# A change to a kernel

A Trainium2 kernel in raw Bass. Each change is traced through the code before it is run; then its result is given, and at the end why.

## The inputs

From the reference program:

~~~python
kernel_name = 'mk_conv_seq_d2_conv_nhwc768_r4_cd877f'
~~~

The reference program's inputs, by name, type and shape:

~~~text
x: float32 [8, 16, 16, 192]
L0_conv_qkv_w: float32 [192, 576]
L0_conv_qkv_b: float32 [576]
L0_conv_proj_w: float32 [192, 192]
L0_conv_proj_b: float32 [192]
L0_conv_rel_pos_h: float32 [27, 16]
L0_conv_rel_pos_w: float32 [27, 16]
L0_conv_norm1_w: float32 [192]
L0_conv_norm1_b: float32 [192]
L0_conv_norm2_w: float32 [192]
L0_conv_norm2_b: float32 [192]
L0_conv_fc1_w: float32 [192, 768]
L0_conv_fc1_b: float32 [768]
L0_conv_fc2_w: float32 [768, 192]
L0_conv_fc2_b: float32 [192]
L1_conv_wq: float32 [192, 576]
L1_conv_bq: float32 [576]
L1_conv_wk: float32 [192, 576]
L1_conv_bk: float32 [576]
L1_conv_wv: float32 [192, 576]
L1_conv_bv: float32 [576]
L1_conv_rel_pos_0: float32 [31, 48]
L1_conv_rel_pos_1: float32 [31, 48]
L1_conv_wo: float32 [576, 192]
L1_conv_bo: float32 [192]
L1_conv_ln1_scale: float32 [192]
L1_conv_ln1_offset: float32 [192]
L1_conv_ln2_scale: float32 [192]
L1_conv_ln2_offset: float32 [192]
L1_conv_w1: float32 [192, 768]
L1_conv_b1: float32 [768]
L1_conv_w2: float32 [768, 192]
L1_conv_b2: float32 [192]
~~~

## The kernel

This version passes the check below. Parts that the changes do not touch are left out, as marked.

~~~python
from contextlib import ExitStack
import numpy as np
import concourse.bass as bass
from concourse import mybir
F32 = mybir.dt.float32
F32R = mybir.dt.float32r
ALU = mybir.AluOpType
ACT = mybir.ActivationFunctionType
AX = mybir.AxisListType
P = 128
B, H, W, C = 8, 16, 16, 192
T = H * W
NT = T // P
CH = C // 2
MLP = 4 * C
NM = MLP // P
EPS = 1e-5
HEADS = 12
WS = 14
D0 = C // HEADS
D1 = 48
GH0 = CH // D0
NPAIR = HEADS // 2
N0 = WS * WS
HT0 = N0 // 2
NREM = T - N0
EDGE = H - WS
# ... lines 28 to 34 stand in the diff
            for q in range(3) for s, j in ((0, 0), (0, 1), (1, 0), (0, 2), (0, 3), (1, 1))]
class Img:
    def __init__(self, pair, par):
        self.pair, self.par = pair, par
    def at(self, per, k):
        return self.pair * (2 * per) + (self.par * per + k)
    def counts(self, per, k):
        value = self.at(per, k)
        return not isinstance(value, int) or value > 0
    def index0(self):
        return isinstance(self.pair, int) and self.pair == 0 and self.par == 0
# ... lines 46 to 70 left out
def build(nc, a, out):
    with ExitStack() as ctx:
# ... lines 73 to 79 left out
        def sem(name):
            return ctx.enter_context(nc.semaphore(name))
        bank = [ctx.enter_context(nc.psum_tensor(f"bank{i}", [P, 512], F32)) for i in range(8)]
        S_BANK, PT_BANK, O_BANK, G_BANK = bank[0:3], bank[3:5], bank[5], bank[6:8]
        Y_BANK = O_BANK
        x_all = sb("x_all", [P, B * NT, C])
        x_view = a["x"].rearrange("b (t r) w c -> (r w) (b t) c", t=NT)
        out_view = out.rearrange("b (t r) w c -> (r w) (b t) c", t=NT)
        ident = sb("ident", [P, P])
        early_sizes = {"KP0": HEADS * N0, "QR0_0": HEADS * RPAD, "QR0_1": HEADS * RPAD, "KR0_0": HEADS * NREM,
                       "KR0_1": HEADS * NREM, "V0_0": 2 * HEADS * 32, "V0_1": 2 * HEADS * 32,
                       "VR0_0": HEADS * 32, "VR0_1": HEADS * 32,
                       "relw_h0": WS * GH0 * WS, "relw_w0": WS * GH0 * WS}
        early = lent("early", [P, sum(early_sizes.values())])
        late_shapes = {"fc1_0": (CH, 2, MLP), "fc1_1": (CH, 2, MLP),
                       "wq1": (CH, 2, HEADS * D1), "wk1": (CH, 2, HEADS * D1), "wv1": (CH, 2, HEADS * D1)}
        high = {name: sb(f"{name}_high", list(shape), F32R) for name, shape in late_shapes.items()}
        relw1 = [sb("relw_h1", [CH, H, 2, H]), sb("relw_w1", [CH, W, 2, W])]
# ... lines 98 to 103 left out
        wqkv0 = sb("wqkv0", [CH, 2, 3 * C])
        wproj0 = sb("wproj0", [P, 3, C])
        fc1w, fc1_low = zip(*(whole_and_low(f"fc1w{l}", [CH, 2, MLP]) for l in range(2)))
        fc2w = [sb(f"fc2w{l}", [P, NM, C]) for l in range(2)]
        wq1, wq1_low = whole_and_low("wq1", [CH, 2, HEADS * D1])
        wk1, wk1_low = whole_and_low("wk1", [CH, 2, HEADS * D1])
        wv1, wv1_low = whole_and_low("wv1", [CH, 2, HEADS * D1])
        wo1 = sb("wo1", [P, NPAIR, C])
        lnw = [sb(f"lnw{i}", [CH, 2]) for i in range(4)]
        lnb = [sb(f"lnb{i}", [CH, 2]) for i in range(4)]
        qb0 = sb("qb0", [CH, 2])
        kb0 = sb("kb0", [CH, 2])
        kpad0 = sb("kpad0", [D0, HEADS])
# ... lines 117 to 119 left out
        vb0 = sb("vb0", [P, 3])
        vb1 = sb("vb1", [P, NPAIR])
        obias = [sb(f"obias{l}", [P, C]) for l in range(2)]
        fc2b = [sb(f"fc2b{l}", [P, C]) for l in range(2)]
        flip = sb("flip", [31, 31])
        flip27 = sb("flip27", [27, 27])
        reltab = [sb("reltab_h0", [CH, 27]), sb("reltab_w0", [CH, 27]),
                  sb("reltab_h1", [CH, 31]), sb("reltab_w1", [CH, 31])]
        blk0 = sb("blk0", [CH, GH0])
        blk1 = sb("blk1", [CH, 2])
        relw = [carve(CH, "relw_h0", WS, GH0, WS), carve(CH, "relw_w0", WS, GH0, WS)] + relw1
# ... lines 131 to 136 left out
        lnst = sb("lnst", [P, NT, 6])
        lnag = sb("lnag", [P, NT, 2])
        lnve = sb("lnve", [P, NT])
        lnrs = sb("lnrs", [P, NT])
        mhalf = sb("mhalf", [P, NT])
        xhat = sb("xhat", [P, NT, C])
# ... lines 143 to 145 left out
        xbias = sb("xbias", [P, NT, C])
        Q1 = [sb(f"Q_{i}", [K1ROWS, HEADS, T]) for i in range(2)]
        K1 = [sb(f"K_{i}", [K1ROWS, HEADS, T]) for i in range(2)]
        Q0, K0 = Q1, K1
        dense = [sb("dense_q", [CH, NPAIR, T]), sb("dense_k", [CH, NPAIR, T])]
        rel_dense = sb("rel_dense", [P, 3, T])
        QR0 = [carve(K1ROWS, f"QR0_{i}", HEADS, RPAD) for i in range(2)]
        KR0 = [carve(K1ROWS, f"KR0_{i}", HEADS, NREM) for i in range(2)]
        KP0 = carve(K1ROWS, "KP0", HEADS, N0)
        xr0 = sb("xr0", [CH, 2, NREM])
        xm0 = rel_dense[0:CH].rearrange("p g t -> p (g t)")[:, 0:2 * N0].rearrange("p (c t) -> p c t", c=2)
        V0 = [carve(HT0, f"V0_{i}", 2, HEADS, 32) for i in range(2)]
        VR0 = [carve(NREM, f"VR0_{i}", HEADS, 32) for i in range(2)]
        area = sb("area", [P, 2 * NT * HEADS * 64 + (8 + NPAIR) * T])
        PTm0 = area[0:HT0, 0:HEADS * 2 * N0].rearrange("p (h k q) -> p h k q", h=HEADS, k=2)
        hT = [area[:, i * NM * T:(i + 1) * NM * T].rearrange("p (m t) -> p m t", m=NM) for i in range(2)]
        V1 = [area[:, i * 1536:(i + 1) * 1536].rearrange("p (t h d) -> p t h d", t=NT, h=HEADS) for i in range(2)]
        PT1 = area[:, 3072:3072 + 8 * T].rearrange("p (b k q) -> p b k q", b=4, k=2)
        AO1 = area[:, 3072 + 8 * T:3072 + (8 + NPAIR) * T].rearrange("p (q t) -> p q t", q=NPAIR)
        PTr0 = area[0:NREM, HEADS * 2 * N0:HEADS * 2 * N0 + NPAIR * P].rearrange("p (h q) -> p h q", h=NPAIR)
        AO0 = area[:, HEADS * 2 * N0 + NPAIR * P:HEADS * 2 * N0 + NPAIR * P + 3 * T].rearrange("p (q t) -> p q t", q=3)
        relnat = []
        for i, (n, rep, d) in enumerate(((27, GH0, D0), (27, GH0, D0), (31, 2, D1), (31, 2, D1))):
            relnat.append(area[0:n, (16 + i) * P:(16 + i) * P + rep * d].rearrange("r (h d) -> r h d", d=d))
        nmax = sb("nmax", [P, 3, 2])
        esum = sb("esum", [P, 3, 2])
        rsum = sb("rsum", [P, 3, 2])
        Pb = [sb(f"Pb{i}", [P, 2, T]) for i in range(3)]
        ld_x0 = sem("ld_x0")
        ld_x = sem("ld_x")
        ld_norm = sem("ld_norm")
        ld_first = sem("ld_first")
        ld_w = sem("ld_w")
# ... lines 179 to 186 stand in the diff
        relw_h0_done = sem("relw_h0_done")
        relw_w0_done = sem("relw_w0_done")
        relw_done = sem("relw_done")
        kpad_done = sem("kpad_done")
        obias_done = sem("obias_done")
        w1_high = sem("w1_high")
        w1_low = sem("w1_low")
        out_done = sem("out_done")
        xdone = [sem(f"xdone{i}") for i in range(4)]
        def col(v, n, off=0, p=CH):
            return v[off:off + p * n].rearrange("(c p) -> p c", p=p)
        def bcast(v, n=P):
            return v.partition_broadcast(n)
        def norm_loads(i, w_, b_):
            return [(lnw[i][:], col(a[w_], 2)), (lnb[i][:], col(a[b_], 2))]
        def table_loads(i, name):
            r_, rep, d = relnat[i].shape
# ... lines 204 to 213 stand in the diff
        rest += [(obias[0][:], bcast(a["L0_conv_proj_b"])), (obias[1][:], bcast(a["L1_conv_bo"]))]
        later = [(fc1w[0][:], a["L0_conv_fc1_w"].rearrange("(c p) n -> p c n", p=CH)),
                 (fc2w[0][:], a["L0_conv_fc2_w"].rearrange("(m p) n -> p m n", p=P)),
                 (wq1[:], a["L1_conv_wq"].rearrange("(c p) n -> p c n", p=CH)),
                 (wk1[:], a["L1_conv_wk"].rearrange("(c p) n -> p c n", p=CH)),
                 (wv1[:], a["L1_conv_wv"].rearrange("(c p) n -> p c n", p=CH)),
                 (fc1w[1][:], a["L1_conv_w1"].rearrange("(c p) n -> p c n", p=CH)),
                 (fc2w[1][:], a["L1_conv_w2"].rearrange("(m p) n -> p m n", p=P)),
                 (qb1[:], col(a["L1_conv_bq"], NPAIR)), (kb1[:], col(a["L1_conv_bk"], NPAIR)),
                 (fc1b[0][:], col(a["L0_conv_fc1_b"], NM, p=P)), (fc1b[1][:], col(a["L1_conv_b1"], NM, p=P)),
# ... lines 224 to 227 left out
        late = []
        for j in range(4):
            late.append((wproj0[32 * j:32 * j + D0, :, :],
                         a["L0_conv_proj_w"].rearrange("(q j d) n -> j d q n", j=4, d=D0)[j]))
            late.append((vb0[32 * j:32 * j + D0, :], qkvb[2 * C:].rearrange("(q j d) -> j d q", j=4, d=D0)[j]))
        for j in range(2):
            late.append((wo1[64 * j:64 * j + D1, :, :],
                         a["L1_conv_wo"].rearrange("(q j d) n -> j d q n", j=2, d=D1)[j]))
# ... lines 236 to 247 stand in the diff
        class Norm:
            def __init__(self, l, x_before):
                self.l, self.x_before = l, x_before
                self.stats = sem(f"ln_stats{l}")
                self.eps = sem(f"ln_eps{l}")
                self.rstd = sem(f"ln_rstd{l}")
                self.xhat = sem(f"ln_xhat{l}")
            def dve_stats(self, eng, n):
                s, v = self.x_before(n)
                eng.wait_ge(s, v)
                for t in range(NT):
                    nc.vector.bn_stats(lnst[:, t, :], self.x(n, t)).then_inc(self.stats, 1)
                eng.wait_ge(self.stats, n.at(2 * NT, NT))
                land(eng, "dve")
                for t in range(NT):
                    nc.vector.bn_aggr(lnag[:, t, :], lnst[:, t, :]).then_inc(self.stats, 1)
            def x(self, n, t):
                return x_all[:, bass.ds(n.at(NT, t), 1), :].rearrange("p a c -> p (a c)")
            def pool_rstd(self, eng, n):
                eng.wait_ge(self.stats, n.at(2 * NT, 2 * NT))
# ... lines 268 to 271 left out
            def dve_xhat(self, eng, n, transposed, per, k):
# ... lines 273 to 275 left out
                for t in range(NT):
                    nc.vector.tensor_scalar(xhat[:, t, :], self.x(n, t), lnag[:, t, 0:1], lnrs[:, t:t + 1],
                                            ALU.subtract, ALU.mult).then_inc(self.xhat, 1)
        class Mlp:
            def __init__(self, l, func, x_sem, done, last):
                self.l, self.func, self.done, self.last = l, func, done, last
                self.norm = Norm(2 * l + 1, lambda n: (x_sem, n.at(1, 1)))
# ... lines 283 to 302 left out
            def pe_norm(self, eng, n):
                for c in range(2):
                    if n.counts(2, 0):
                        eng.wait_ge(self.xn[c], n.at(2, 0))
                    for t in range(NT):
                        eng.wait_ge(self.norm.xhat, n.at(NT, t + 1))
                        mm = nc.tensor.transpose(G_BANK[c][0:CH, t * P:(t + 1) * P],
                                                 xhat[:, t, c * CH:(c + 1) * CH], ident[:])
                    mm.then_inc(self.xt[c], 1)
            def act_norm(self, eng, n):
# ... lines 313 to 315 left out
                for dst in (xnT, xnH):
                    nc.scalar.activation(dst[:, 0, :], G_BANK[0][0:CH, 0:T], ACT.Identity,
                                         scale=lnw[2 * self.l + 1][:, 0:1], bias=lnb[2 * self.l + 1][:, 0:1])\
                      .then_inc(self.xn[0], 1)
            def dve_norm(self, eng, n):
# ... lines 321 to 323 left out
                for dst in (xnT, xnH):
                    nc.vector.tensor_scalar(dst[:, 1, :], G_BANK[1][0:CH, 0:T], lnw[2 * self.l + 1][:, 1:2],
# ... lines 326 to 349 left out
            def pe_down(self, eng, n):
# ... lines 351 to 354 left out
                for t in range(NT):
                    for m in range(NM):
                        mm = nc.tensor.matmul(ybank[:, t * C:(t + 1) * C], hT[n.parity][:, m, t * P:(t + 1) * P],
                                              fc2w[self.l][:, m, :], start=(m == 0), stop=(m == NM - 1))
                mm.then_inc(self.y, 1)
            def pool_back(self, eng, n):
                s, v = self.norm.x_before(n)
# ... lines 362 to 364 left out
                nc.gpsimd.tensor_tensor(xbias[:], x_all[:, bass.ds(n.at(NT, 0), NT), :],
                                        fc2b[self.l][:].unsqueeze(1).broadcast_to([P, NT, C]),
# ... lines 367 to 374 left out
            def start(self, eng, which, attention, part):
                if which == "pe":
                    for b in range(2):
                        eng.wait_ge(attention.g_out[b], B * attention.G_OUTS[b])
# ... lines 379 to 391 left out
            def run(self, eng, which, between=None, following=None):
# ... lines 393 to 453 left out
        class Attention:
            def __init__(self, l, x_before, done, units, pv_after):
# ... lines 456 to 477 left out
                self.g_out = [sem(s + "g0out"), sem(s + "g1out")]
                self.scat = sem(s + "scatter")
                self.relscat = sem(s + "relscat")
# ... lines 481 to 527 left out
            def g_free(self, eng, n, b, outs_before):
                if n.counts(self.G_OUTS[b], outs_before):
                    eng.wait_ge(self.g_out[b], n.at(self.G_OUTS[b], outs_before))
            def pe_transpose_x(self, eng, n):
                for c in range(2):
                    self.g_free(eng, n, c, 0)
                    for t in range(NT):
                        eng.wait_ge(self.norm.xhat, n.at(NT, t + 1))
# ... lines 536 to 538 left out
            def act_xn(self, eng, n):
# ... lines 540 to 543 left out
                nc.scalar.activation(xnT[:, 0, :], G_BANK[0][0:CH, 0:T], ACT.Identity,
                                     scale=lnw[2 * self.l][:, 0:1], bias=lnb[2 * self.l][:, 0:1]).then_inc(self.g_out[0], 1)
            def dve_xn(self, eng, n):
# ... lines 547 to 550 left out
                nc.vector.tensor_scalar(xnT[:, 1, :], G_BANK[1][0:CH, 0:T], lnw[2 * self.l][:, 1:2],
                                        lnb[2 * self.l][:, 1:2], ALU.mult, ALU.add).then_inc(self.g_out[1], 1)
            def xn_ready(self, eng, n):
                for b in range(2):
                    eng.wait_ge(self.g_out[b], n.at(self.G_OUTS[b], 1))
# ... lines 556 to 569 left out
            def dve_back(self, eng, n):
                eng.wait_ge(self.y, n.at(1, 1))
                eng.wait_ge(self.xb, n.at(1, 1))
                nc.vector.tensor_tensor(x_all[:, bass.ds(n.at(NT, 0), NT), :],
                                        Y_BANK[:, 0:NT * C].rearrange("p (t c) -> p t c", t=NT), xbias[:],
                                        ALU.add).then_inc(self.done, 1)
            def run(self, eng, which, meanwhile=None, between={}, started=False, before_v=None, following=None):
                fronts = {"pe": self.pe_fronts, "act": self.act_fronts, "dve": self.dve_fronts}[which]
                slot = {"pe": self.pe_slot, "act": self.act_slot, "dve": self.dve_slot}[which]
                for k in sorted(fronts):
# ... lines 580 to 585 left out
                    if k in between:
                        between[k](eng)
# ... lines 588 to 599 left out
                def step(n, has_prev, has_next):
# ... lines 601 to 604 left out
                    for u in range(self.NU):
                        slot(eng, n, u, has_prev, ahead)
                        if not has_next:
                            for part in {"pe": {5: ("transpose",)}, "act": {6: ("xn",)},
                                         "dve": {3: ("stats",), 4: ("xhat",), 6: ("xn",)}}[which].get(u, ()):
                                following(eng, part)
# ... lines 611 to 662 left out
            def run_pool(self, eng, following, started=False, before_front=None, after_front=None):
                def front(n):
                    self.norm.pool_rstd(eng, n)
                    self.pool_front(eng, n)
                if not started:
                    self.norm.pool_rstd(eng, Img(0, 0))
# ... lines 669 to 673 left out
                def step(n, has_prev, has_next):
                    if has_next:
                        front(n.next())
                    else:
                        following(eng)
                    self.pool_xbias(eng, n)
                image_loop(eng, step)
        class Attention0(Attention):
# ... lines 682 to 687 left out
            def tiles(self, u):
                return [(P, N0, N0)] * 2 if self.units[u][0] == "main" else [(P, NREM + N0, NREM)]
            def emit_scores(self, eng, n, u):
                kind, h = self.units[u]
                p = n.parity
                if u == 0:
# ... lines 694 to 710 stand in the diff
                pb, ptb = Pb[u % 3], PT_BANK[u % 2]
                if kind == "main":
                    for kc in range(2):
                        for t in range(2):
                            mm = nc.tensor.transpose(ptb[0:HT0, kc * T + t * P:kc * T + (t + 1) * P],
                                                     pb[:, t, kc * HT0:(kc + 1) * HT0], ident[:])
                    return mm
                return nc.tensor.transpose(ptb[0:NREM, 0:P], pb[:, 0, 0:NREM], ident[:])
            def pt_views(self, u):
                kind, h = self.units[u]
                if kind == "main":
                    return (PTm0[:, h, :, :].rearrange("p k (r c) -> p k r c", c=WS),
                            PT_BANK[u % 2][0:HT0, :].rearrange("p (k r c) -> p k r c", k=2, c=W)[:, :, 0:WS, 0:WS])
                return PTr0[:, h, :], PT_BANK[u % 2][0:NREM, 0:P]
            def pt_free(self, u):
                return 3, u // 6 - 2
            def pe_values(self, eng, n, q):
# ... lines 728 to 736 left out
                for kc in range(2):
                    for j in range(4):
                        nc.tensor.matmul(O_BANK[32 * j:32 * j + 32, 0:N0], V0[p][:, kc, 4 * q + j, :],
                                         PTm0[:, 4 * q + j, kc, :], start=(kc == 0), stop=(kc == 1))
                for j in range(4):
                    mm = nc.tensor.matmul(O_BANK[32 * j:32 * j + 32, N0:T], VR0[p][:, 4 * q + j, :],
                                          PTr0[:, 2 * q + j // 2, RPAD * (j % 2):RPAD * (j % 2) + NREM],
                                          start=True, stop=True)
                mm.then_inc(self.pv, 1)
            def ao_view(self, q):
                return AO0[:, q, :].rearrange("p (r c) -> p r c", c=W)
            def act_ao(self, eng, n, q):
# ... lines 749 to 752 left out
                e = EDGE * WS
                parts = ((ao[:, 0:WS, WS:W], N0, e), (ao[:, WS:H, 0:WS], N0 + e, e),
                         (ao[:, WS:H, WS:W], N0 + 2 * e, EDGE * EDGE))
                for dst, at, k in parts:
                    nc.scalar.copy(dst, O_BANK[:, at:at + k].rearrange("p (r c) -> p r c", c=dst.shape[2]))\
                      .then_inc(self.ao[0], 1)
            def dve_ao(self, eng, n, q):
# ... lines 760 to 763 left out
                nc.vector.tensor_copy(self.ao_view(q)[:, 0:WS, 0:WS],
                                      O_BANK[:, 0:N0].rearrange("p (r c) -> p r c", c=WS)).then_inc(self.ao[1], 1)
            def pe_back(self, eng, n):
# ... lines 767 to 770 left out
                for t in range(NT):
                    for q in range(3):
                        mm = nc.tensor.matmul(Y_BANK[:, t * C:(t + 1) * C], AO0[:, q, t * P:(t + 1) * P],
                                              wproj0[:, q, :], start=(q == 0), stop=(q == 2))
                mm.then_inc(self.y, 1)
            def xn_views(self, c):
                return (xm0[:, c, :].rearrange("p (r c) -> p r c", c=WS),
                        G_BANK[c][0:CH, 0:T].rearrange("p (r c) -> p r c", c=W)[:, 0:WS, 0:WS])
# ... lines 779 to 794 left out
            def pe_qk(self, eng, n, g):
                self.xn_ready(eng, n)
                for b in range(2):
                    self.g_free(eng, n, b, 1 + g)
                    for c in range(2):
                        mm = nc.tensor.matmul(G_BANK[b][0:CH, 0:T], wqkv0[:, c, b * C + g * CH:b * C + (g + 1) * CH],
                                              xnT[:, c, :], start=(c == 0), stop=(c == 1))
                    mm.then_inc(self.g_rdy[b], 1)
            def act_q(self, eng, n, g):
                eng.wait_ge(self.g_rdy[0], n.at(6, 2 + g))
                if g == 0:
                    if n.counts(16 * 2 * GH0, 0):
                        eng.wait_ge(self.scat, n.at(16 * 2 * GH0, 0))
                    if n.counts(6, 0):
                        eng.wait_ge(self.g_rdy[0], n.at(6, 0))
                nc.scalar.activation(self.qd[:, g, :], G_BANK[0][0:CH, 0:T], ACT.Identity,
                                     bias=qb0[:, g:g + 1]).then_inc(self.g_out[0], 1)
            def dve_k(self, eng, n, g):
                eng.wait_ge(self.g_rdy[1], n.at(5, 2 + g))
                if g == 0:
                    if n.counts(16 * 2 * GH0, 0):
                        eng.wait_ge(self.scat, n.at(16 * 2 * GH0, 0))
                nc.vector.tensor_scalar(self.kd[:, g, :], G_BANK[1][0:CH, 0:T], kb0[:, g:g + 1], D0 ** -0.5,
                                        ALU.add, ALU.mult).then_inc(self.g_out[1], 1)
            def pe_v(self, eng, n):
                for t in range(2):
                    self.g_free(eng, n, t, 4)
                    for c in range(2):
                        eng.wait_ge(self.xmain[c], n.at(1, 1))
                        mm = nc.tensor.matmul(G_BANK[t][0:HT0, 0:C], xm0[:, c, t * HT0:(t + 1) * HT0],
                                              wqkv0[:, c, 2 * C:3 * C], start=(c == 0), stop=(c == 1))
# ... lines 826 to 828 left out
                for c in range(2):
                    mm = nc.tensor.matmul(G_BANK[0][0:NREM, 0:C], xr0[:, c, :], wqkv0[:, c, 2 * C:3 * C],
                                          start=(c == 0), stop=(c == 1))
                mm.then_inc(self.g_rdy[0], 1)
            def act_v(self, eng, n):
# ... lines 834 to 836 left out
                nc.scalar.copy(V0[n.parity][:, 0, :, 0:D0], G_BANK[0][0:HT0, 0:C].rearrange("p (h d) -> p h d", d=D0))\
                  .then_inc(self.g_out[0], 1)
                eng.wait_ge(self.g_rdy[0], n.at(6, 6))
                nc.scalar.copy(VR0[n.parity][:, :, 0:D0], G_BANK[0][0:NREM, 0:C].rearrange("p (h d) -> p h d", d=D0))\
                  .then_inc(self.g_out[0], 1)
            def dve_v(self, eng, n):
# ... lines 843 to 845 left out
                nc.vector.tensor_copy(V0[n.parity][:, 1, :, 0:D0],
                                      G_BANK[1][0:HT0, 0:C].rearrange("p (h d) -> p h d", d=D0))\
                  .then_inc(self.g_out[1], 1)
            def pe_rel(self, eng, n, b):
                eng.wait_ge(self.g_out[0], n.at(6, 3))
                if isinstance(n.pair, int) and n.pair == 0:
                    eng.wait_ge(relw_h0_done, WS)
                    eng.wait_ge(relw_w0_done, WS)
                self.g_free(eng, n, b, 3)
                lines = G_BANK[b][0:GH0 * WS, :].rearrange("p (i x) -> p i x", i=H)
                qv = self.qd[:, :, :].rearrange("k g (r c) -> k r g c" if b else "k g (r c) -> k c g r", c=W)
                for i in range(WS):
                    mm = nc.tensor.matmul(lines[:, i:H:WS, :], relw[1 - b][:, i, :, :].rearrange("k h w -> k (h w)"),
                                          qv[:, i:H:WS, :, :], start=True, stop=True)
                mm.then_inc(self.g_rdy[b], 1)
            def dve_rel(self, eng, n):
                eng.wait_ge(self.g_rdy[1], n.at(5, 4))
                if n.counts(16 * 2 * GH0, 0):
                    eng.wait_ge(self.relscat, n.at(16 * 2 * GH0, 0))
                m = GH0 * WS
                nc.vector.tensor_copy(self.reld[0].rearrange("p g (r c) -> p g r c", c=W),
                                      G_BANK[1][0:m, :].rearrange("p (r g c) -> p g r c", g=2, c=W)).then_inc(self.g_out[1], 1)
            def act_rel(self, eng, n):
                eng.wait_ge(self.g_rdy[0], n.at(6, 4))
                if n.counts(16 * 2 * GH0, 0):
                    eng.wait_ge(self.relscat, n.at(16 * 2 * GH0, 0))
# ... lines 872 to 877 stand in the diff
                    eng.wait_ge(self.g_out[0], n.at(6, 3))
                    land(eng, "sp")
                    eng.wait_ge(self.g_out[1], n.at(5, 3))
                    land(eng, "sp")
                    if n.counts(self.NU, -self.NU):
                        eng.wait_ge(self.s_rdy, n.at(self.NU, -self.NU))
                    land(eng, "sp")
                    if n.counts(6, -6):
                        eng.wait_ge(self.gath, n.at(6, -6))
                    land(eng, "sp")
                    for h in range(GH0):
                        for src, dst in ((self.qd, Q0), (self.kd, K0)):
                            eng.dma_start(dst[p][0:D0, h:HEADS:GH0, :], src[h * D0:(h + 1) * D0, :, :]).then_inc(self.scat, 16)
                    eng.wait_ge(self.g_out[1], n.at(5, 4))
# ... lines 892 to 901 stand in the diff
                with eng.Fori(1, B // 2) as pair:
                    image(Img(pair, 0))
                    image(Img(pair, 1))
            def pool_front(self, eng, n):
                p, e = n.parity, EDGE * WS
                self.xn_ready(eng, n)
# ... lines 908 to 910 left out
                cuts = ((0, e, slice(0, WS), slice(WS, W)), (e, 2 * e, slice(WS, H), slice(0, WS)),
                        (2 * e, NREM, slice(WS, H), slice(WS, W)))
                def gather(dst, src, semaphore):
                    v = src.rearrange("p h (r c) -> p h r c", c=W)
                    for lo, hi, r, c in cuts:
                        nc.gpsimd.tensor_copy(dst[:, :, lo:hi].rearrange("p h (r c) -> p h r c", c=c.stop - c.start),
                                              v[:, :, r, c]).then_inc(semaphore, 1)
                gather(xr0[:, :, :], xnT[:, :, :], self.xgath)
                eng.wait_ge(self.scat, n.at(16 * 2 * GH0, 16 * 2 * GH0))
# ... lines 920 to 922 left out
                gather(KR0[p][0:D0], K0[p][0:D0], self.gath)
                eng.wait_ge(self.relscat, n.at(16 * 2 * GH0, 16 * 2 * GH0))
                land(eng, "pool")
                gather(QR0[p][0:K0ROWS], Q0[p][0:K0ROWS], self.gath)
            def setup(self):
                self.qd, self.kd = dense[0][:, 0:2, :], dense[1][:, 0:2, :]
                self.reld = [dense[i][0:GH0 * WS, 2:4, :] for i in range(2)]
# ... lines 930 to 938 left out
        class Attention1(Attention):
# ... lines 940 to 947 left out
            def emit_scores(self, eng, n, u):
                p = n.parity
                if u == 0:
                    eng.wait_ge(self.scat, n.at(64, 64))
                    eng.wait_ge(self.relscat, n.at(64, 64))
                    eng.wait_ge(self.relscat_w, n.at(64, 64))
                for t in range(NT):
                    mm = nc.tensor.matmul(S_BANK[u % 3][:, t * T:(t + 1) * T], Q1[p][:, u, t * P:(t + 1) * P],
                                          K1[p][:, u, :], start=True, stop=True)
                return mm
            def emit_probsT(self, eng, n, u):
                for kc in range(2):
                    for t in range(NT):
# ... lines 961 to 987 left out
            def pe_back(self, eng, n):
# ... lines 989 to 991 left out
                for t in range(NT):
                    for q in range(NPAIR):
                        mm = nc.tensor.matmul(Y_BANK[:, t * C:(t + 1) * C], AO1[:, q, t * P:(t + 1) * P],
                                              wo1[:, q, :], start=(q == 0), stop=(q == NPAIR - 1))
                mm.then_inc(self.y, 1)
            def act_xn(self, eng, n):
# ... lines 998 to 1001 left out
                for dst, done in ((xnT, self.x_whole[0]), (xnH, self.g_out[0])):
                    nc.scalar.activation(dst[:, 0, :], G_BANK[0][0:CH, 0:T], ACT.Identity,
                                         scale=lnw[2][:, 0:1], bias=lnb[2][:, 0:1]).then_inc(done, 1)
            def dve_xn(self, eng, n):
# ... lines 1006 to 1009 left out
                for dst, done in ((xnT, self.x_whole[1]), (xnH, self.g_out[1])):
                    nc.vector.tensor_scalar(dst[:, 1, :], G_BANK[1][0:CH, 0:T], lnw[2][:, 1:2], lnb[2][:, 1:2],
                                            ALU.mult, ALU.add).then_inc(done, 1)
                for c in range(2):
                    eng.wait_ge(self.x_whole[c], n.at(1, 1))
                    eng.wait_ge(self.g_out[c], n.at(11, 1))
# ... lines 1016 to 1025 left out
            def act_q(self, eng, n, g):
# ... lines 1027 to 1032 left out
                nc.scalar.activation(self.qd[:, g, :], G_BANK[0][0:CH, 0:T], ACT.Identity,
                                     bias=qb1[:, g:g + 1]).then_inc(self.g_out[0], 1)
            def dve_k(self, eng, n, g):
# ... lines 1036 to 1039 left out
                nc.vector.tensor_scalar(self.kd[:, g, :], G_BANK[1][0:CH, 0:T], kb1[:, g:g + 1], D1 ** -0.5,
                                        ALU.add, ALU.mult).then_inc(self.g_out[1], 1)
# ... lines 1042 to 1054 left out
            def act_v(self, eng, n, t):
# ... lines 1056 to 1058 left out
                nc.scalar.copy(*self.v_views(n, t, 0)).then_inc(self.g_out[0], 1)
            def dve_v(self, eng, n, t):
# ... lines 1061 to 1063 left out
                nc.vector.tensor_copy(*self.v_views(n, t, 1)).then_inc(self.g_out[1], 1)
            def pe_rel(self, eng, n):
                eng.wait_ge(self.g_out[0], n.at(11, 7))
                for b in range(2):
                    self.g_free(eng, n, b, 7)
                    for i in range(8):
                        for s in range(4):
                            v = self.qd[:, 3 * (s % 2):3 * (s % 2) + 3, :].rearrange("k g (r c) -> k g r c", c=W)
# ... lines 1072 to 1077 left out
            def rel_views(self, b, s):
                rows = slice(64 * s, 64 * s + 64)
                src = G_BANK[b][rows, 0:8 * 48]
                dst = self.reld[rows, :, :].rearrange("p g (r c) -> p g r c", c=W)
                if s == 0:
                    return dst[:, :, 8 * b:8 * b + 8, :], src.rearrange("p (r g c) -> p g r c", g=3, c=W)
                return dst[:, :, :, 8 * b:8 * b + 8], src.rearrange("p (c g r) -> p g r c", g=3, r=H)
            def act_rel(self, eng, n):
                eng.wait_ge(self.g_rdy[0], n.at(10, 8))
                if n.counts(64, 0):
                    eng.wait_ge(self.relscat, n.at(64, 0))
                    eng.wait_ge(self.relscat_w, n.at(64, 0))
                for s in range(2):
                    nc.scalar.copy(*self.rel_views(0, s)).then_inc(self.g_out[0], 1)
            def dve_rel(self, eng, n):
                eng.wait_ge(self.g_rdy[1], n.at(10, 8))
                if n.counts(64, 0):
                    eng.wait_ge(self.relscat, n.at(64, 0))
                    eng.wait_ge(self.relscat_w, n.at(64, 0))
                for s in range(2):
                    nc.vector.tensor_copy(*self.rel_views(1, s)).then_inc(self.g_out[1], 1)
            def sp(self, eng):
                def image(n):
# ... lines 1101 to 1103 left out
                    land(eng, "sp")
                    eng.wait_ge(self.g_out[0], n.at(11, 7))
                    land(eng, "sp")
                    for j in range(2):
                        eng.dma_start(Q1[p][0:D1, j:HEADS:2, :], self.qd[D1 * j:D1 * (j + 1), :, :]).then_inc(self.scat, 16)
                    eng.wait_ge(self.g_out[1], n.at(11, 7))
                    land(eng, "sp")
                    for j in range(2):
                        eng.dma_start(K1[p][0:D1, j:HEADS:2, :], self.kd[D1 * j:D1 * (j + 1), :, :]).then_inc(self.scat, 16)
                    for b in range(2):
                        eng.wait_ge(self.g_out[b], n.at(11, 9))
                        land(eng, "sp")
                    self.scatter_rel(eng, n, (0, 1))
# ... lines 1117 to 1121 left out
            def scatter_rel(self, eng, n, halves):
                for s in halves:
                    for j in range(2):
                        at = K1REL + H * (s // 2)
                        first = 6 * (s % 2) + j
                        eng.dma_start(Q1[n.parity][at:at + H, first:first + 5:2, :],
                                      self.reld[32 * s + H * j:32 * s + H * (j + 1), :, :])\
                           .then_inc((self.relscat, self.relscat_w)[s // 2], 16)
            def pool_front(self, eng, n):
                if n.counts(self.NU, -self.NU):
                    eng.wait_ge(self.s_rdy, n.at(self.NU, -self.NU))
                for b in range(2):
                    eng.wait_ge(self.g_out[b], n.at(11, 9))
                land(eng, "pool")
                self.scatter_rel(eng, n, (2, 3))
            def start(self, eng, which, mlp, part):
# ... lines 1138 to 1142 left out
                elif part == "stats":
                    self.norm.dve_stats(eng, n)
                elif part == "xhat":
                    eng.wait_ge(mlp.xt[1], B)
                    self.norm.dve_xhat(eng, n, self.g_rdy[1], 10, -9)
# ... lines 1148 to 1150 left out
            def setup(self):
                self.qd, self.kd, self.reld = dense[0][:], dense[1][:], rel_dense[:]
# ... lines 1153 to 1164 left out
        a0 = Attention0(0, lambda n: (ld_x0 if n.index0() else ld_x, 16), xdone[0], L0_UNITS, {6 * q + 5: [q] for q in range(3)})
        m0 = Mlp(0, ACT.Gelu, xdone[0], xdone[1], False)
        a1 = Attention1(1, lambda n: (xdone[1], n.at(1, 1)), xdone[2], [("main", h) for h in range(HEADS)],
                        {2 * q + 1: [q] for q in range(NPAIR)})
        m1 = Mlp(1, ACT.Gelu_apprx_tanh, xdone[2], xdone[3], True)
        a0.setup()
        a1.setup()
        stages = (a0, m0, a1, m1)
        def stage_start(eng, i):
            if i:
# ... lines 1175 to 1183 stand in the diff
        relw_spec = ((WS, GH0, blk0), (WS, GH0, blk0), (H, 2, blk1), (W, 2, blk1))
        def spread(engine, i):
            win, heads, blk = relw_spec[i]
            for line in range(win):
                row = reltab[i][:, win - 1 - line:2 * win - 1 - line]
                yield engine.tensor_tensor(relw[i][:, line, :, :], row.unsqueeze(1).broadcast_to([CH, heads, win]),
                                           blk[:].unsqueeze(2).broadcast_to([CH, heads, win]), ALU.mult)
        def table_products(layer):
            for i in (2 * layer, 2 * layer + 1):
                n = reltab[i].shape[1]
                nc.tensor.matmul(tab_bank[0:CH, 32 * i:32 * i + n], relnat[i].rearrange("r h d -> r (h d)"),
                                 (flip, flip27)[layer == 0][:], start=True, stop=True).then_inc(prep_pe, 1)
        def pe_meanwhile(pe):
            pe.wait_ge(ld_w, 16 * len(rest))
            table_products(1)
            pe.wait_ge(prep_dve, 4)
            pe.wait_ge(prep_dve, 6)
            for l, (w, k) in enumerate(((wproj0, 3), (wo1, NPAIR))):
                for q in range(k):
                    mm = nc.tensor.matmul(O_BANK[:, l * C:(l + 1) * C], vbc[l][:, q, :], w[:, q, :],
                                          start=(q == 0), stop=(q == k - 1))
# ... lines 1205 to 1210 stand in the diff
                nc.vector.tensor_copy(reltab[i][:], tab_bank[0:CH, 32 * i:32 * i + 31]).then_inc(prep_dve, 1)
            dve.wait_ge(ld_zeroed, 16 * len(late))
            for l, (v, k) in enumerate(((vb0, 3), (vb1, NPAIR))):
                nc.vector.tensor_copy(vbc[l], v[:].unsqueeze(2).broadcast_to([P, k, P])).then_inc(prep_dve, 1)
            nc.vector.tensor_scalar(KP0[0:D0], kpad0[:].unsqueeze(2).broadcast_to([D0, HEADS, N0]), D0 ** -0.5, None,
                                    ALU.mult).then_inc(kpad_done, 1)
            dve.wait_ge(prep_pe, 6)
            dve.wait_ge(ld_w, 16 * len(rest))
            for l in range(2):
                nc.vector.tensor_tensor(obias[l][:], O_BANK[:, l * C:(l + 1) * C], obias[l][:], ALU.add)\
# ... lines 1221 to 1237 left out
                    instruction.then_inc(relw_done, 1)
        @block.sync
        def _(sp):
            sp.dma_start(x_all[:, 0:NT, :], x_view[:, 0:NT, :]).then_inc(ld_x0, 16)
            for dst, src in for_norm:
                sp.dma_start(dst, src).then_inc(ld_norm, 16)
# ... lines 1244 to 1257 stand in the diff
                    sp.dma_start(dst, src).then_inc(ld_later, 16)
                sp.wait_ge(ld_odd, 16 * len(late_odd))
            a0.sp(sp, load_later)
            stage_start(sp, 1)
            a1.sp(sp)
            with sp.Fori(0, B) as n:
                sp.wait_ge(xdone[3], n + 1)
                sp.dma_start(out_view[:, bass.ds(n * NT, NT), :], x_all[:, bass.ds(n * NT, NT), :]).then_inc(out_done, 16)
            sp.wait_ge(out_done, 16 * B)
# ... lines 1267 to 1283 stand in the diff
            m0.run_pool(pool, pool_weights1, lambda e: a1.norm.pool_rstd(e, Img(0, 0)))
            stage_start(pool, 2)
            for v in V1:
                nc.gpsimd.memset(v[:, :, :, D1:64], 0.0).then_inc(prep_pool, 1)
            a1.run_pool(pool, following=lambda e: m1.norm.pool_rstd(e, Img(0, 0)), started=True,
                        after_front=lambda e: m1.low_weights(e, nc.gpsimd))
# ... lines 1290 to 1292 left out
        def _(pe):
            pe.wait_ge(ld_norm, 16 * len(for_norm))
            def tables(pe):
                pe.wait_ge(ld_first, 16 * len(first))
                table_products(0)
            a0.run(pe, "pe", pe_meanwhile, {2: tables}, following=lambda e, part: m0.start(e, "pe", a0, part))
            stage_start(pe, 1)
            pe.wait_ge(ld_later, 16 * len(later))
            m0.run(pe, "pe", following=lambda e, part: a1.start(e, "pe", m0, part))
            pe.wait_ge(relw_done, H + W)
            pe.wait_ge(w1_low, 3)
            def v_space(pe):
                stage_start(pe, 2)
                pe.wait_ge(prep_pool, 3)
            a1.run(pe, "pe", started=True, before_v=v_space, following=lambda e, part: m1.start(e, "pe", a1, part))
            stage_start(pe, 3)
# ... lines 1309 to 1322 stand in the diff
            stage_start(act, 3)
# ... lines 1324 to 1347 stand in the diff
            a1.run(dve, "dve", started=True, following=lambda e, part: m1.start(e, "dve", a1, part))
            stage_start(dve, 3)
            m1.run(dve, "dve")
def shape_constants():
    c = {"c_ident": np.eye(P), "c_flip31": np.eye(31)[::-1], "c_flip27": np.eye(27)[::-1]}
    ch = np.arange(CH)
    c["c_blk0"] = ch[:, None] // D0 == np.arange(GH0)
    c["c_blk1"] = ch[:, None] // D1 == np.arange(2)
    t = np.arange(T)
    c["c_hot0"] = np.concatenate([np.arange(WS)[:, None] == (t // W) % WS, np.arange(WS)[:, None] == (t % W) % WS])
    c["c_hot1"] = np.concatenate([np.arange(H)[:, None] == t // W, np.arange(W)[:, None] == t % W])
    grid = t.reshape(H, W)
    parts = [grid[:WS, WS:].ravel(), grid[WS:, :WS].ravel(), grid[WS:, WS:].ravel()]
# ... lines 1361 to 1363 left out
    c["c_hotrem"] = np.concatenate([c["c_hot0"][:, rem], mask])
    c["c_qwin"] = np.concatenate([np.arange(3)[:, None] == window, np.zeros((3, RPAD - NREM))], axis=1)
    kh, kw = np.arange(N0) // WS, np.arange(N0) % WS
    pad = [kw >= EDGE, kh >= EDGE, (kh >= EDGE) | (kw >= EDGE)]
    c["c_hotpad"] = np.concatenate([np.arange(WS)[:, None] == kh, np.arange(WS)[:, None] == kw,
                                    np.where(np.stack(pad), 0.0, NEG)])
    return {k: np.ascontiguousarray(v, dtype=np.float32) for k, v in c.items()}
def kernel(**inputs):
# ... lines 1372 to 1379 left out
    out = nc.dram_tensor("out", (B, H, W, C), F32, kind="ExternalOutput").ap()
# ... lines 1381 to 1383 left out
~~~

## The check

Each version is built for the chip and then run in the instruction-level simulator with its race detector on. The run must end, and the outputs must be finite and agree with the reference within bounds. A version can fail by a data race, a semaphore race, a deadlock, NaN or inf, wrong values, a read of memory that it has not written, or a refusal by the build. The simulator fills memory that was never written with NaN and refuses most reads of bytes that still belong to an earlier tile.

## Change 1, to the kernel above

~~~diff
--- before.py
+++ after.py
@@ -28,7 +28,7 @@
 RPAD = 64
 K0ROWS = D0 + 2 * WS
 KR0ROWS = K0ROWS + 3
-K1REL = 64
+K1REL = D1
 K1ROWS = K1REL + 2 * H
 NEG = -1.0e30
 L0_UNITS = [("main", 4 * q + j) if s == 0 else ("rem", 2 * q + j)
@@ -179,8 +179,10 @@
         ld_later = sem("ld_later")
         ld_zeroed = sem("ld_zeroed")
         ld_odd = sem("ld_odd")
+        ld_const = sem("ld_const")
         zeroed = sem("zeroed")
-        zeroed_more = sem("zeroed_more")
+        zeroed_pad = sem("zeroed_pad")
+        zeroed_v = sem("zeroed_v")
         prep_pe = sem("prep_pe")
         prep_dve = sem("prep_dve")
         prep_pool = sem("prep_pool")
@@ -204,10 +206,10 @@
             return [(relnat[i], a[name].unsqueeze(1).broadcast_to([r_, rep, d]))]
         qkvb = a["L0_conv_qkv_b"]
         for_norm = [(ident[:], a["c_ident"])] + norm_loads(0, "L0_conv_norm1_w", "L0_conv_norm1_b")
-        first = [(flip27[:], a["c_flip27"]), (blk0[:], a["c_blk0"])]
+        first = [(wqkv0[:], a["L0_conv_qkv_w"].rearrange("(c p) n -> p c n", p=CH)),
+                 (flip27[:], a["c_flip27"]), (blk0[:], a["c_blk0"])]
         first += table_loads(0, "L0_conv_rel_pos_h") + table_loads(1, "L0_conv_rel_pos_w")
-        first += [(wqkv0[:], a["L0_conv_qkv_w"].rearrange("(c p) n -> p c n", p=CH)),
-                  (qb0[:], col(qkvb, 2)), (kb0[:], col(qkvb, 2, C)),
+        first += [(qb0[:], col(qkvb, 2)), (kb0[:], col(qkvb, 2, C)),
                   (kpad0[:], qkvb[C:2 * C].rearrange("(h d) -> d h", d=D0))]
         rest = [(flip[:], a["c_flip31"]), (blk1[:], a["c_blk1"])]
         rest += table_loads(2, "L1_conv_rel_pos_0") + table_loads(3, "L1_conv_rel_pos_1")
@@ -236,12 +238,11 @@
             late.append((vb1[64 * j:64 * j + D1, :], a["L1_conv_bv"].rearrange("(q j d) -> j d q", j=2, d=D1)[j]))
         def per_head(v):
             return v.unsqueeze(1).broadcast_to([v.shape[0], HEADS, v.shape[1]])
-        late.append((KP0[D0:KR0ROWS], per_head(a["c_hotpad"])))
         def constant_rows(i):
-            return [(K1[i][D0:K0ROWS], per_head(a["c_hot0"])), (K1[i][K1REL:K1ROWS], per_head(a["c_hot1"])),
+            return [(K1[i][D0:K0ROWS], per_head(a["c_hot0"])),
                     (KR0[i][D0:KR0ROWS], per_head(a["c_hotrem"])), (QR0[i][K0ROWS:KR0ROWS], per_head(a["c_qwin"]))]
-        late += constant_rows(0)
-        late_odd = constant_rows(1)
+        first_rows = constant_rows(0) + [(KP0[D0:KR0ROWS], per_head(a["c_hotpad"]))]
+        late_odd = constant_rows(1) + [(K1[i][K1REL:K1ROWS], per_head(a["c_hot1"])) for i in range(2)]
         landed = {e: sem(f"landed_{e}") for e in ("pe", "dve", "pool", "sp")}
         def land(eng, name):
             eng.sem_inc(landed[name], 1)
@@ -694,17 +695,17 @@
                     eng.wait_ge(self.scat, n.at(16 * 2 * GH0, 16 * 2 * GH0))
                     eng.wait_ge(self.relscat, n.at(16 * 2 * GH0, 16 * 2 * GH0))
                 if kind == "main":
-                    k = K0[p][:, h, :].rearrange("k (r c) -> k r c", c=W)[:, 0:WS, 0:WS]
+                    k = K0[p][0:K0ROWS, h, :].rearrange("k (r c) -> k r c", c=W)[:, 0:WS, 0:WS]
                     for t in range(2):
                         mm = nc.tensor.matmul(S_BANK[u % 3][:, t * N0:(t + 1) * N0],
-                                              Q0[p][:, h, t * P:(t + 1) * P], k, start=True, stop=True)
+                                              Q0[p][0:K0ROWS, h, t * P:(t + 1) * P], k, start=True, stop=True)
                     return mm
                 eng.wait_ge(self.gath, n.at(6, 6))
                 land(eng, "pe")
                 for j in range(2):
                     for keys, lo, hi in ((KR0[p], 0, NREM), (KP0, NREM, NREM + N0)):
                         mm = nc.tensor.matmul(S_BANK[u % 3][RPAD * j:RPAD * (j + 1), lo:hi],
-                                              QR0[p][:, 2 * h + j, :], keys[:, 2 * h + j, :], start=True, stop=True)
+                                              QR0[p][0:KR0ROWS, 2 * h + j, :], keys[0:KR0ROWS, 2 * h + j, :], start=True, stop=True)
                 return mm
             def emit_probsT(self, eng, n, u):
                 kind, h = self.units[u]
@@ -872,6 +873,11 @@
                 m = GH0 * WS
                 nc.scalar.copy(self.reld[1].rearrange("p g (r c) -> p g r c", c=W),
                                G_BANK[0][0:m, :].rearrange("p (c g r) -> p g r c", g=2, r=H)).then_inc(self.g_out[0], 1)
+            def scatter_rel(self, eng, p, heads):
+                for h in heads:
+                    for i in range(2):
+                        eng.dma_start(Q0[p][D0 + i * WS:D0 + (i + 1) * WS, h:HEADS:GH0, :],
+                                      self.reld[i][h * WS:(h + 1) * WS, :, :]).then_inc(self.relscat, 16)
             def sp(self, eng, after_first):
                 def image(n):
                     p = n.parity
@@ -892,10 +898,7 @@
                     land(eng, "sp")
                     eng.wait_ge(self.g_out[0], n.at(6, 4))
                     land(eng, "sp")
-                    for h in range(GH0):
-                        for i in range(2):
-                            eng.dma_start(Q0[p][D0 + i * WS:D0 + (i + 1) * WS, h:HEADS:GH0, :],
-                                          self.reld[i][h * WS:(h + 1) * WS, :, :]).then_inc(self.relscat, 16)
+                    self.scatter_rel(eng, p, range(GH0 // 2) if n.index0() else range(GH0))
                 image(Img(0, 0))
                 after_first()
                 image(Img(0, 1))
@@ -1175,9 +1178,9 @@
                 eng.wait_ge(xdone[i - 1], B)
         ctx.enter_context(nc.allow_non_contiguous_dma(reason="bias vectors to columns, a few KB once"))
         block = ctx.enter_context(nc.Block())
-        zero_dve = [K1[0], KP0, V0[0], V0[1]]
-        zero_pool = [vb0, vb1, wproj0, wo1, KR0[0], KR0[1], QR0[0], QR0[1], VR0[0], VR0[1]]
-        NZ = len(zero_dve) + len(zero_pool)
+        zero_weights = [vb0, wproj0, vb1, wo1]
+        zero_pad = [QR0[i][0:K0ROWS, :, NREM:RPAD] for i in range(2)]
+        zero_v = VR0 + V0
         vbc = [area[:, 0:3 * P].rearrange("p (q m) -> p q m", q=3),
                area[:, 3 * P:(3 + NPAIR) * P].rearrange("p (q m) -> p q m", q=NPAIR)]
         tab_bank = O_BANK
@@ -1205,6 +1208,8 @@
                 mm.then_inc(prep_pe, 1)
             pe.wait_ge(obias_done, 2)
             pe.wait_ge(kpad_done, 1)
+            pe.wait_ge(ld_const, 16 * len(first_rows))
+            pe.wait_ge(zeroed_pad, 2)
         def dve_meanwhile(dve):
             dve.wait_ge(prep_pe, 4)
             for i in (2, 3):
@@ -1244,14 +1249,10 @@
             for dst, src in first:
                 sp.dma_start(dst, src).then_inc(ld_first, 16)
             sp.dma_start(x_all[:, NT:, :], x_view[:, NT:, :]).then_inc(ld_x, 16)
-            sp.wait_ge(zeroed, NZ)
+            sp.wait_ge(zeroed, len(zero_weights))
             for dst, src in late:
                 sp.dma_start(dst, src).then_inc(ld_zeroed, 16)
-            for dst, src in rest:
-                sp.dma_start(dst, src).then_inc(ld_w, 16)
-            sp.wait_ge(zeroed_more, 1)
             def load_later():
-                sp.wait_ge(zeroed_more, 3)
                 for dst, src in late_odd:
                     sp.dma_start(dst, src).then_inc(ld_odd, 16)
                 for dst, src in later:
@@ -1267,17 +1268,19 @@
         @block.gpsimd
         def _(pool):
             nc.gpsimd.memset(mhalf[:], -0.5).then_inc(prep_pool, 1)
-            for z in zero_pool:
+            for z in zero_weights:
                 nc.gpsimd.memset(z[:], 0.0).then_inc(zeroed, 1)
+            for z in zero_pad:
+                nc.gpsimd.memset(z, 0.0).then_inc(zeroed_pad, 1)
             pool.wait_ge(prep_pool, 1)
             def tables(pool):
-                for z in (Q1[0], K1[1]):
-                    nc.gpsimd.memset(z[:], 0.0).then_inc(zeroed_more, 1)
+                pool.wait_ge(a0.norm.xhat, NT)
+                for z in zero_v:
+                    nc.gpsimd.memset(z[:], 0.0).then_inc(zeroed_v, 1)
                 pool.wait_ge(prep_dve, 2)
                 for instruction in spread(nc.gpsimd, 1):
                     instruction.then_inc(relw_w0_done, 1)
-                nc.gpsimd.memset(Q1[1][:], 0.0).then_inc(zeroed_more, 1)
-                pool.wait_ge(ld_zeroed, 16 * len(late))
+                pool.wait_ge(ld_const, 16 * len(first_rows))
             a0.run_pool(pool, following=lambda e: m0.norm.pool_rstd(e, Img(0, 0)), before_front=tables)
             stage_start(pool, 1)
             pool.wait_ge(ld_later, 16 * len(later))
@@ -1309,14 +1312,22 @@
             m1.run(pe, "pe")
         @block.scalar
         def _(act):
+            for dst, src in first_rows:
+                act.dma_start(dst, src).then_inc(ld_const, 16)
+            for dst, src in rest:
+                act.dma_start(dst, src).then_inc(ld_w, 16)
             act.wait_ge(ld_norm, 16 * len(for_norm))
             def loaded(act):
                 act.wait_ge(ld_first, 16 * len(first))
-                act.wait_ge(zeroed, NZ)
+            def scatter_first(act):
+                act.wait_ge(a0.g_out[0], 4)
+                act.wait_ge(a0.g_out[1], 4)
+                a0.scatter_rel(act, 0, range(GH0 // 2, GH0))
+                act.wait_ge(zeroed_v, 4)
             def start_mlp0(act, part):
                 act.wait_ge(ld_later, 16 * len(later))
                 m0.start(act, "act", a0, part)
-            a0.run(act, "act", between={2: loaded}, following=start_mlp0)
+            a0.run(act, "act", between={2: loaded, 7: scatter_first}, following=start_mlp0)
             stage_start(act, 1)
             m0.run(act, "act", act_weights1, following=lambda e, part: a1.start(e, "act", m0, part))
             a1.run(act, "act", m1.act_weights, started=True, following=lambda e, part: m1.start(e, "act", a1, part))
@@ -1324,24 +1335,21 @@
             m1.run(act, "act")
         @block.vector
         def _(dve):
-            def zero(buffers):
-                for z in buffers:
-                    nc.vector.memset(z[:], 0.0).then_inc(zeroed, 1)
-            zero(zero_dve[:1])
             dve.wait_ge(ld_norm, 16 * len(for_norm))
             def tables(dve):
                 dve.wait_ge(ld_first, 16 * len(first))
-                dve.wait_ge(zeroed, NZ)
                 dve.wait_ge(prep_pe, 2)
                 for i in (0, 1):
                     nc.vector.tensor_copy(reltab[i][:], tab_bank[0:CH, 32 * i:32 * i + 27]).then_inc(prep_dve, 1)
                 dve.wait_ge(prep_dve, 2)
                 for instruction in spread(nc.vector, 0):
                     instruction.then_inc(relw_h0_done, 1)
+            def zeros_there(dve):
+                dve.wait_ge(zeroed_v, 4)
             def start_mlp0(dve, part):
                 dve.wait_ge(ld_later, 16 * len(later))
                 m0.start(dve, "dve", a0, part)
-            a0.run(dve, "dve", dve_meanwhile, {0: lambda e: zero(zero_dve[1:2]), 1: lambda e: zero(zero_dve[2:]), 2: tables},
+            a0.run(dve, "dve", dve_meanwhile, {2: tables, 6: zeros_there},
                    following=start_mlp0)
             stage_start(dve, 1)
             m0.run(dve, "dve", dve_tables1, following=lambda e, part: a1.start(e, "dve", m0, part))
~~~

### Trace

1. The diff in order.
   - `K1REL` goes 64 to 48, so `K1ROWS` goes 96 to 80.
   - Semaphores `ld_const`, `zeroed_pad` and `zeroed_v` arrive, and `zeroed_more` leaves.
   - `wqkv0` moves to the front of `first`.
   - The constant rows of image parity 0 and of KP0 move to `first_rows`. Both `c_hot1` loads are now in `late_odd`.
   - Layer 0 score matmuls are cut to rows 0:44 and 0:47.
   - `scatter_rel` is factored out, and for image 0 it is split between SP and ACT.
   - The zero lists shrink to four weights, two QR0 pads and four V tiles.
   - PE meanwhile gains two waits. SP loses `rest` and the `zeroed_more` waits. Pool memsets are reordered. ACT issues `first_rows` and `rest`, plus `scatter_first` at key 7. DVE loses its memsets and gains `zeros_there` at key 6.

2. Which rows does layer 0 still read that nobody writes? A main unit reads rows 0:44 of Q0 and K0. Q0 rows 0:16 come from `scat`, and rows 16:30 and 30:44 from the two `reld` scatters. K0 rows 0:16 come from `scat` and 16:44 from `c_hot0`. Rows 44:80 are not read, so the lost memsets of Q1 and K1 leave no gap.

3. Remainder units read 47 rows. KR0 has 0:16 from the Pool gather and 16:47 (31 rows) from `c_hotrem`. QR0 has 0:44, columns 0:60, from the gather, columns 60:64 from `zero_pad`, and rows 44:47 over all 64 columns from `c_qwin`. KP0 has 0:16 from DVE's `tensor_scalar` of `kpad0` and 16:47 from `c_hotpad`. Each byte has one writer, and the writers touch disjoint rows or columns, so no order between them is needed.

4. Layer 1 reads all 80 rows. Q1 rows 0:48 come from two DMAs per image. `at = K1REL + H * (s // 2)` gives 48 and 64, 16 rows each, ending at 80. K1 rows 48:80 are `c_hot1` (32 rows). The old rows 48:64 no longer exist. Stationary and moving operands both start at partition 0 with K=80, and DMA destinations at partition 48 are not engine operands.

5. Do the constants land before they are read? PE waits `ld_const` at 16*4 = 64 at the end of `pe_meanwhile`, beside `kpad_done`, which already guarded KP0 there. Pool waits it too before its front. Parity 1 and both `c_hot1` loads sit in `late_odd`, five DMAs. SP waits `ld_odd` at 80 before `image(Img(0, 1))`, whose `scat` increments PE waits for. Layer 1 comes later still. The `c_hot1` write to K1[0] runs beside image 0, but on rows 48:80 against reads of 0:44.

6. The zeroed weights: Pool does four memsets and SP waits `zeroed` at 4, then issues `late`. DVE waits `ld_zeroed` at its length before the `vbc` copies, and PE waits `prep_dve` 6 behind those before reading `wproj0` and `wo1`. That chain is whole.

7. `zeroed_pad` is raised twice, and PE waits 2. The transpose of the remainder probabilities reads all 128 partitions, pad queries included. The pad columns are zeros in every one of the 47 rows (`c_qwin` carries zeros there too), so their scores are finite.

8. V tiles: Pool clears VR0 and V0, four memsets, after waiting `a0.norm.xhat` at NT = 2. Could that stall? `xhat` for image 0 needs `rstd`, which `run_pool` does at its start when `not started`. The exact place of `before_front` is in left-out lines, but the name and the printed order put it after `pool_rstd(Img(0, 0))`. DVE's xhat does not wait for the V zeros. DVE waits `zeroed_v` 4 at key 6 and ACT at key 7. Whether those keys precede `dve_v` and `act_v` depends on the left-out `fronts`. PE then sees the zeros through the g_out increments that follow.

9. The split scatter. GH0 = 6. SP sends heads 0..2 for image 0, six DMAs, 96; ACT sends heads 3..5, six DMAs, 96. The sum is 192 = 16*2*GH0, what PE and Pool await. For image 1 SP sends all twelve, reaching 384; a middle image again adds 192, and image 7 ends at 1536.

10. Could 192 be met by 96 from SP image 0 plus 96 from SP image 1? SP's image 1 scatter needs `g_out[1]` at 9 and `g_out[0]` at 10. Those come from `dve_rel` and `act_rel` of image 1, each of which first waits `relscat` at 192. So no image 1 increment exists until ACT's six have completed. The same waits protect `reld` from being overwritten while the ACT DMAs read it.

11. ACT's reads of `reld`: `reld[1]` is ACT's own copy, the fourth increment of `g_out[0]` (xn, q, q, rel); `reld[0]` is DVE's, the fourth of `g_out[1]`. Both are waited at 4. The destination heads h, h+6 of Q0[0] differ from SP's, and nothing clears Q1[0] any more.

12. Can ACT hang there? `g_out[0]` at 4 needs `act_rel` already issued, so key 7 must lie after it; the front table is left out. `g_out[1]` at 4 needs DVE's `dve_rel`, PE's `pe_rel`, `relw_h0` from DVE and `relw_w0` from Pool. Pool needs `prep_dve` 2, DVE needs `prep_pe` 2, and PE needs `ld_first`. None of these waits on an ACT action past rel. SP's half has no dependency on ACT's half. No cycle is printed.

13. `rest` is now issued by ACT at the start. `relnat[2:4]` lie in `area` from column 2304, above `vbc`, which ends at 1152, and PE waits `ld_w`. The wait on all of `ld_w` in DVE stays before `obias`. None of the printed destinations was in a zero list. ACT is a legal HWDGE issuer by the Trainium skill's page on DMA, and completion is awaited at full counts, as that page requires.

14. `first` keeps its entries and is waited at its full length. Removing NZ from ACT and DVE leaves only the V tiles needing a zero guard, covered in step 8. No printed line still names NZ or `zeroed_more`.

15. Weighing: no printed fault is found. The riskiest access is ACT's half of the image 0 scatter on the shared `relscat`, closed by `eng.wait_ge(self.relscat, n.at(16 * 2 * GH0, 0))` in both rel copies. What remains is the place of keys 6 and 7 in unseen fronts. The forecast is a pass.

Verdict before the run: it passes the check (chance of passing: 82 in 100).

### Result

The version passed the check.

## Why change 1 passed

A near version failed with a data race:

~~~text
RaceCondition: Single-core race (core 0)
WRITE(early) without proper synchronization with prior op WRITE(early) which is Pool instruction #10, but this WRITE is only synchronized with Pool instructions through #4. The current op is SDMA packets on HWDGE queue of Activation (qActDynamicHW) engines 0,1,2 (#2 on engine 0).
Prior Instruction I-393 :  PL Memset out=[dt.float32@early_set+2412:[[9984, 80], [64, 12], [1, 4]]] mode=Const constant=0  update:S[zeroed_pad]++1
[cut]
~~~

From that version to this one:

~~~diff
--- before.py
+++ after.py
@@ -1180,5 +1180,5 @@
         block = ctx.enter_context(nc.Block())
         zero_weights = [vb0, wproj0, vb1, wo1]
-        zero_pad = [QR0[i][:, :, NREM:RPAD] for i in range(2)]
+        zero_pad = [QR0[i][0:K0ROWS, :, NREM:RPAD] for i in range(2)]
         zero_v = VR0 + V0
         vbc = [area[:, 0:3 * P].rearrange("p (q m) -> p q m", q=3),
~~~

The rule is the checker's, taken from its message: two writes to the same bytes need an order. Here nothing orders Pool's `zero_pad` memsets before the DMAs that ACT issues for `first_rows` as its first work, with no wait on `zeroed_pad`. They must therefore touch different bytes.

One of those DMAs writes `QR0[i][K0ROWS:KR0ROWS]`, rows 44:47, over all 64 columns. The line `QR0[i][0:K0ROWS, :, NREM:RPAD]` keeps the memset on rows 0:44, columns 60:64. PE waits for both, with `ld_const` at 64 and `zeroed_pad` at 2.

The near version cleared every partition of the tile. Its message shows 80 partitions, 12 heads and 4 columns at offset 2412, which is KP0's 2352 plus 60, the pad of `QR0_0`. Rows 44:47 of that pad are also written by the `c_qwin` load. The message does not name the DMA's source; this load is likely, since it spans three partitions and the message lists engines 0,1,2. Both writers put zero in the shared bytes, so the overlap would not have altered values.

On a chip. No chip run of this version is shown, and a pass in the simulator leaves that open.

The trace in hindsight. The forecast was right. Step 3 decided it: it split QR0 into gathered columns 0:60 of rows 0:44, pad columns 60:64 of those rows, and `c_qwin` rows 44:47, and found the writers disjoint. That is the very property the near version lacks. Step 15 nevertheless ranked the split `relscat` scatter as the riskiest access. Steps 8 and 12 rested on left-out lines for the places of `before_front` and of keys 6 and 7. The pass settles those doubts for the simulator: the waits were met and no race on the V tiles was reported.

To carry over. When whole-tile clears ordered before constant loads become partial clears with no wait between, intersect each clear's partitions and columns with each load's; even equal values written twice count as a race for the checker.
